# A change to a kernel

A Trainium2 kernel in raw Bass. Each change is traced through the code before it is run; then its result is given, and at the end why.

## The inputs

From the reference program:

~~~python
kernel_name = 'mk_adj_preln_d2_adj_r2_9c2e24'
_drawn_inputs = setup_inputs
def setup_inputs(seed: int=0):
    np.random.seed(seed)
    _w = jnp.asarray
    def _rec_inputs():
        import jax
        import jax.numpy as jnp
        _gk = jax.random.key(seed)
        x = -0.0005207 + 1.001 * jax.random.normal(jax.random.fold_in(_gk, 1), (4096, 128), jnp.float32)
        _w = (1.0 + jnp.arange(4096, dtype=jnp.float32)) ** (-0.5)
        _w = _w / _w.mean()
        _pij = jnp.clip(0.00390625 * _w[:, None] * _w[None, :], 0.0, 1.0)
        _a = jax.random.uniform(jax.random.fold_in(_gk, 2), (4096, 4096)) < _pij
        _a = jnp.logical_or(_a, jnp.eye(4096, dtype=bool))
        _af = _a.astype(jnp.float32)
        _af = _af * jax.random.uniform(jax.random.fold_in(_gk, 3), (4096, 4096), jnp.float32, 0.05, 1)
        adj = _af
        return (x, adj)
    x, adj = _rec_inputs()
    def _L0_gnn_setup():
        import jax, jax.numpy as jnp
        import numpy as np
        N = 4096
        D_IN = 128
        D_OUT = 128
        key = jax.random.key(seed)
        k1, k2, k3 = jax.random.split(key, 3)
        input = jax.random.normal(k1, (N, D_IN), dtype=jnp.float32)
        adjacencyMatrix = jax.random.uniform(k2, (N, N), dtype=jnp.float32)
        W = jax.random.normal(k3, (D_OUT, D_IN), dtype=jnp.float32) * (1.0 / np.sqrt(D_IN))
        return {'input': input, 'adjacencyMatrix': adjacencyMatrix, 'W': W}
    _L0_gnn_all = _L0_gnn_setup()
    _L0_gnn_in = {k: v for k, v in _L0_gnn_all.items() if k in ('W',)}
    del _L0_gnn_all
    def _L1_gnn_setup():
        import jax, jax.numpy as jnp
        import numpy as np
        N = 10000
        D = 128
        F = 128
        K = F // 8
        key = jax.random.key(seed)
        k1, k2, k3, k4, k5 = jax.random.split(key, 5)
        h = jax.random.normal(k1, (N, D), dtype=jnp.float32)
        adj = jax.random.uniform(k2, (N, N), dtype=jnp.float32)
        W1 = jax.random.normal(k3, (D, K), dtype=jnp.float32) * 0.05
        W2 = jax.random.normal(k4, (K, D, F), dtype=jnp.float32) * 0.05
        b = jax.random.normal(k5, (K, F), dtype=jnp.float32) * 0.05
        return {'h': h, 'adj': adj, 'W1': W1, 'W2': W2, 'b': b}
    _L1_gnn_all = _L1_gnn_setup()
    _L1_gnn_in = {k: v for k, v in _L1_gnn_all.items() if k in ('W1', 'W2', 'b')}
    del _L1_gnn_all
    return {'x': x, 'adj': adj, 'L0_gnn_W': _L0_gnn_in['W'], 'L1_gnn_W1': _L1_gnn_in['W1'], 'L1_gnn_W2': _L1_gnn_in['W2'], 'L1_gnn_b': _L1_gnn_in['b']}
def setup_inputs(seed=0):
    import zlib
    import numpy as np
    out = dict(_drawn_inputs(seed))
    spreads = {}
    factors = {}
    for name, (base, spread) in spreads.items():
        noise = np.random.default_rng([zlib.crc32(name.encode()), seed]).standard_normal(out[name].shape)
        drawn = base * np.exp(spread * noise) if base else spread * noise
        out[name] = jnp.asarray(drawn.astype(out[name].dtype))
    for name, factor in factors.items():
        out[name] = (out[name] * factor).astype(out[name].dtype)
    return out
~~~

## The kernel

This version passes the check below. Parts that the changes do not touch are left out, as marked.

~~~python
from contextlib import ExitStack
import concourse.bass as bass
from concourse import mybir
P = 128
ALU = mybir.AluOpType
ACT = mybir.ActivationFunctionType
F32 = mybir.dt.float32
F32R = mybir.dt.float32r
class Steps:
    def __init__(self, sem, base=0):
        self.sem, self.base, self.n = sem, base, 0
    def inc(self, instruction):
        instruction.then_inc(self.sem, 1)
        self.n += 1
    def wait(self, eng):
        eng.wait_ge(self.sem, self.base + self.n)
def two_graph_layers(nc, x_in, adj, adj_t, w_t, w1, w2, b, out):
    N, F = x_in.shape
    K = w1.shape[1]
    T = N // P
    CH = 512
    NC = N // CH
    G = CH // P
    E = 3
    TR = 15
    SPLIT = (0, 2, 4, 6)
    SB = 3
    RS = 4
    NS = 4
    KQ = CH // F
    Q = K // KQ
    UJ = 4
    NU = T // UJ
    EPS = 1e-5
    W2_STEP = 20
    X_LOADS = [(0, 4), (4, 16), (16, T)]
    X_LOTS = [(0, 4, 0, -1), (4, 16, 1, 1), (16, 24, 2, 13), (24, T, 2, 17)]
    assert F == P and NC == 8 and NU == 8
    with ExitStack() as ctx:
        def sb(name, shape, dtype=F32):
            return ctx.enter_context(nc.sbuf_tensor(name, shape, dtype))
        def sem(name):
            return ctx.enter_context(nc.semaphore(name))
        def alloc(stack, name, shape, dtype=F32):
            return stack.enter_context(nc.sbuf_tensor(name, shape, dtype))
        xs = sb("xs", [P, N])
        tail_sum = sb("tail_sum", [P, CH])
        near = sb("near", [P, 4, P])
        strip_sum = sb("strip_sum", [P, P])
        part_blk = sb("part_blk", [P, 2, P])
# ... lines 51 to 72 left out
        PAIRS = (E + 1) * (E + 4) // 2
# ... lines 74 to 109 left out
        def far_of(k):
            n = (NC - 1 - E - k // G) * CH
            if n <= 0:
                return None
            if n == CH:
                return far0[:, (k % 2) * CH:(k % 2 + 1) * CH]
            return far1[:, 0:n] if k % 2 else far0[:, 0:n]
        FAR_TILES = (NC - 1 - E) * G
        ps = [ctx.enter_context(nc.psum_tensor(f"ps{i}", [P, CH], F32)) for i in range(8)]
# ... lines 119 to 122 left out
        def mix_bank(q, t):
            return ps[q + 2 * (t % 2)] if q >= 2 else ps[q]
        def scalar_banks(t):
            return [0] if t == 0 else [0, 1]
        s_x = [sem(f"x_landed{i}") for i in range(len(X_LOADS))]
# ... lines 128 to 130 left out
        s_ring = [sem(f"strip_landed{i}") for i in range(RS)]
        s_unit = [sem(f"unit_landed{i}") for i in range(NU)]
        s_const = sem("constants_set")
        s_natsum = sem("natural_part_summed")
        s_part = sem("part_block_ready")
        s_strip_read = sem("strip_read_by_vector")
# ... lines 137 to 149 left out
        s_v = sem("vector_steps")
# ... lines 151 to 185 left out
        adj_u = adj_t.rearrange("(u j p) i -> u p j i", j=UJ, p=P)
        def tile(buf, t):
            return buf[:, t * P:(t + 1) * P]
        def held_slot(J, c):
            d = J - c
            assert 0 <= d <= E
            before = sum(e + 2 for e in range(d + 1, E + 1))
            return before + (c + (1 if d == E else 0)) % (d + 2)
        def moving(j):
            J = j // G
            return list(range(0, max(0, J - E))) + list(range(J + 1, NC))
        SPARE = {}
# ... lines 198 to 200 left out
        def in_ring(j):
            return 0 if j in SPARE else len(moving(j))
        def ring_slot(j, c):
            if j in SPARE:
                return SPARE[j][moving(j).index(c)]
            return (sum(in_ring(i) for i in range(j)) + moving(j).index(c)) % TR
        def place(j, slot, n=1):
            memory = held[:, :, :, :].rearrange("p a g i -> p (a g) i") if j in SPARE else strips
            return memory[:, slot:slot + n, :]
        def chunk_of(j, c):
            if c in moving(j):
                return place(j, ring_slot(j, c)).rearrange("p c i -> p (c i)")
            return held[:, held_slot(j // G, c), j % G, :]
        def block_of(j, i):
            return chunk_of(j, i // G)[:, (i % G) * P:(i % G + 1) * P]
        def ring_runs(j):
            runs = []
            for c in moving(j):
                slot = ring_slot(j, c)
                if runs and runs[-1][0] + runs[-1][2] == c and runs[-1][1] + runs[-1][2] == slot:
                    runs[-1][2] += 1
                else:
                    runs.append([c, slot, 1])
            return runs
        def strip_loads(j):
            loads = [(place(j, slot, n), c * CH, (c + n) * CH) for c, slot, n in ring_runs(j)]
            J, jj = j // G, j % G
            if jj < G - 1:
                loads.append((held[:, held_slot(J, J), jj, (jj + 1) * P:CH], (j + 1) * P, (J + 1) * CH))
            return loads
        def near_groups(k):
            return range(k // G, min(k // G + E, NC - 1) + 1)
        def free_after(j):
            end = sum(in_ring(i) for i in range(j + 1))
            return max(i + 1 for i in range(-1, j)
                       if i < 0 or (in_ring(i) and in_ring(j) and sum(in_ring(m) for m in range(i)) < end - TR))
        def landed(loads, k, every):
            return 16 * sum(len(loads(i)) for i in range(k % every, k + 1, every))
        def at(buf, start, size):
            return buf[:, bass.ds(start, size)]
        @block.sync
        def _(sp):
            def load_rows(k):
                c = k // G
                if k >= NS:
                    sp.wait_ge(s_part, k - NS + 1)
                if k % G == 0 and c >= 2:
                    sp.wait_ge(s_step, (c - 1) * G)
                    sp.wait_ge(s_strip_read, (c - 1) * G)
                for J in near_groups(k):
                    first = k % G if J == c else 0
                    sp.dma_start(held[:, held_slot(J, c), first:G, (k % G) * P:(k % G + 1) * P],
                                 adj_t[(J * G + first) * P:(J + 1) * CH, k * P:(k + 1) * P].rearrange(
                                     "(j p) i -> p j i", p=P)).then_inc(s_near[k % NS], 16)
                if k < FAR_TILES:
                    if k >= 2:
                        sp.wait_ge(s_natsum, k - 1)
                    sp.dma_start(far_of(k), adj[k * P:(k + 1) * P, (c + E + 1) * CH:N]).then_inc(s_far[k % 2], 16)
            def load_x(i):
                a, b = X_LOADS[i]
                sp.dma_start(xs[:, a * F:b * F].rearrange("p (t f) -> p t f", f=F),
                             x_in[a * P:b * P, :].rearrange("(t p) f -> p t f", p=P)).then_inc(s_x[i], 16)
            def load_strip(j):
                used = max(free_after(j), j - RS + 1)
                if used > 0:
                    sp.wait_ge(s_step, used)
                    sp.wait_ge(s_strip_read, used)
                for dst, a, b in strip_loads(j):
                    sp.dma_start(dst, adj_t[j * P:(j + 1) * P, a:b]).then_inc(s_ring[j % RS], 16)
            load_rows(0)
            load_x(0)
            load_strip(0)
            load_rows(1)
            load_x(1)
            for k in range(1, T):
                if k + 1 < T:
                    load_rows(k + 1)
                if k + 1 == FAR_TILES - G:
                    sp.wait_ge(s_natsum, FAR_TILES - G)
                    load_x(2)
                load_strip(k)
            def load_unit(c, u):
                sp.dma_start(unit[u].rearrange("p (j i) -> p j i", j=UJ),
                             adj_u[u][:, :, bass.ds(c * CH, CH)]).then_inc(s_unit[u], 16)
            sp.wait_ge(s_step, T)
            sp.wait_ge(s_strip_read, T)
            for u in range(NU):
                load_unit(0, u)
            with sp.Fori(1, NC) as c:
                for u in range(NU):
                    sp.wait_ge(s_lo, c * NU + (u + 1 - NU))
                    load_unit(c, u)
            sp.wait_ge(s_out, 16 * NC)
        @block.gpsimd
        def _(pool):
            nc.gpsimd.memset(eps[:, :], EPS).then_inc(s_const, 1)
            nc.gpsimd.memset(zero[:, :], 0.0).then_inc(s_const, 1)
            nc.gpsimd.memset(w1_hi[:, K:P].bitcast(F32), 0.0).then_inc(s_const, 1)
            nc.gpsimd.memset(w1_lo[:, K:P].bitcast(F32), 0.0).then_inc(s_const, 1)
            nc.gpsimd.memset(ones[:, :], 1.0).then_inc(s_const, 1)
            nc.gpsimd.memset(ident[:, :], 0.0).then_inc(s_const, 1)
            pool.wait_ge(s_const, 6)
            nc.gpsimd.affine_select(out=ident[:, :], in_=ident[:, :], compare_op=ALU.not_equal, fill=1.0, base=0,
                                    pattern=[[-1, P]], channel_multiplier=1).then_inc(s_const, 1)
            def split_low(k, q):
                n = k * len(SPLIT) + q
                pool.wait_ge(s_split_hi, n + 1)
                nc.gpsimd.tensor_tensor(chunk_lo[:, n % SB, :], chunk_of(k, SPLIT[q]),
                                        chunk_hi[:, n % SB, :].bitcast(F32), ALU.subtract).then_inc(s_split_lo, 1)
            for k in range(T):
                split_low(k, 0)
                split_low(k, 1)
                pool.wait_ge(s_feat, 2 * (k + 1))
                nc.gpsimd.tensor_tensor(feat_lo[:, k % 2, :], feat[:, k % 2, :], feat_hi[:, k % 2, :].bitcast(F32),
                                        ALU.subtract).then_inc(s_feat_lo, 1)
                split_low(k, 2)
                split_low(k, 3)
            def merge(g, par, t, step):
                idx = g * G + t
                p, a = prods[:, t, :], accs[:, t, :]
                pool.wait_ge(s_bank[Q - 1], idx + 1)
                if len(scalar_banks(t)) > 1:
                    pool.wait_ge(s_bank[1], idx + 1)
                    step.inc(nc.gpsimd.tensor_tensor(a, a, p[:, CH:2 * CH], ALU.add))
                    step.wait(pool)
                step.inc(nc.gpsimd.tensor_tensor(a[:, 0:2 * F], a[:, 0:2 * F], a[:, 2 * F:4 * F], ALU.add))
                step.wait(pool)
                nc.gpsimd.tensor_tensor(tile(sums[:, par, :], t), a[:, 0:F], a[:, F:2 * F],
                                        ALU.add).then_inc(s_sum, 1)
            def low_part(g, par):
                pool.wait_ge(s_mixed_hi, g + 1)
                pool.sem_inc(s_pass, 1)
                dst = bass.ds(g * CH, CH)
                nc.gpsimd.tensor_tensor(mixed_lo[:, dst], sums[:, par, :], mixed_hi[:, dst].bitcast(F32),
                                        ALU.subtract).then_inc(s_mixed, 1)
            def group(g, par, step, low_before=True, sums_used=True):
                for t in range(G):
                    if t == 0 and sums_used:
                        pool.wait_ge(s_mixed, g - 1)
                    merge(g, par, t, step)
                    if t == 2 and low_before:
                        low_part(g - 1, 1 - par)
            per = 2 * sum(len(scalar_banks(t)) for t in range(G))
            step = Steps(s_pool)
            group(0, 0, step, low_before=False, sums_used=False)
            group(1, 1, step, sums_used=False)
            with pool.Fori(1, NC // 2) as it:
                step = Steps(s_pool, it * per)
                group(it * 2, 0, step)
                group(it * 2 + 1, 1, step)
                assert step.n == per
            low_part(NC - 1, 1)
        @block.scalar
        def _(act):
# ... lines 355 to 358 left out
            def sum_rows(k):
                act.wait_ge(s_far[k % 2], 16 * (k // 2 + 1))
                nc.scalar.activation(far_of(k), far_of(k), ACT.Copy,
                                     accum_out=natsum[:, k:k + 1]).then_inc(s_natsum, 1)
            def std_x(lot):
                n = X_LOTS[lot][1] - X_LOTS[lot][0]
                act.wait_ge(s_var, lot + 1)
                nc.scalar.activation(tmp[:, 0, 0:n], tmp[:, 4, 0:n], ACT.Sqrt, bias=zero[:, 0:1]).then_inc(s_std, 1)
            def split_high(k, q):
                n = k * len(SPLIT) + q
                if n >= SB:
                    step, q_before = divmod(n - SB, len(SPLIT))
                    if q_before == len(SPLIT) - 1:
                        act.wait_ge(s_step, step + 1)
                    elif step == T - 1:
                        act.wait_ge(s_done, SPLIT[q_before] + 1)
                    else:
                        act.wait_ge(s_split_used, step * (len(SPLIT) - 1) + q_before + 1)
                act.wait_ge(s_part, k + 1)
                act.wait_ge(s_ring[k % RS], landed(strip_loads, k, RS))
                nc.scalar.activation(chunk_hi[:, n % SB, :], chunk_of(k, SPLIT[q]), ACT.Copy).then_inc(s_split_hi, 1)
            std_x(0)
            sum_rows(0)
            for k in range(T):
                split_high(k, 0)
                act.wait_ge(s_rows, k + 1)
                nc.scalar.activation(root[:, k:k + 1], rows[:, k:k + 1], ACT.Sqrt,
                                     bias=zero[:, 0:1]).then_inc(s_root, 1)
                split_high(k, 1)
                act.wait_ge(s_coef, k + 1)
                if k >= 2:
                    act.wait_ge(s_step, k - 1)
                for dst in (feat, feat_hi):
                    nc.scalar.activation(dst[:, k % 2, :], tile(xs, k), ACT.Relu, scale=coef[:, k % 2, 0:1],
                                         bias=coef[:, k % 2, 1:2]).then_inc(s_feat, 1)
                for lot, (_, _, _, after) in enumerate(X_LOTS):
                    if k == after + 1 and lot > 0:
                        std_x(lot)
                split_high(k, 2)
                if k + 1 < FAR_TILES:
                    sum_rows(k + 1)
                split_high(k, 3)
                if k == FAR_TILES + 1:
                    act.wait_ge(s_natsum, FAR_TILES)
                    act.dma_start(w2_raw[:, :].rearrange("c (k f) -> c k f", f=F),
                                  w2.rearrange("k c f -> c k f")).then_inc(s_w, 16)
                if W2_STEP <= k < W2_STEP + Q:
                    cols = slice((k - W2_STEP) * CH, (k - W2_STEP + 1) * CH)
                    act.wait_ge(s_w, 64)
                    nc.scalar.activation(w2_hi[:, cols], w2_raw[:, cols], ACT.Copy).then_inc(s_w_split, 1)
                    if k == W2_STEP:
# ... lines 410 to 412 left out
            def leave_psum(c):
                if c < NC - 2:
                    act.wait_ge(s_done, c + 1)
                else:
                    act.wait_ge(s_step, T)
                nc.scalar.activation(prop_t[:, c * CH:(c + 1) * CH], total[c][:, :], ACT.Copy).then_inc(s_evac, 1)
            def pass_wait(semaphore, value):
                act.wait_ge(semaphore, value)
                act.sem_inc(s_passed, 1)
            def copy_group(g):
                pass_wait(s_y, g)
                nc.scalar.activation(prop_g[:, :], at(prop_t, g * CH, CH), ACT.Copy).then_inc(s_pg, 1)
            def std(g):
                act.wait_ge(s_var2, g + 1)
                nc.scalar.activation(tmp[:, 0, 0:G], tmp[:, 4, 0:G], ACT.Sqrt, bias=zero[:, 0:1]).then_inc(s_std2, 1)
            def normed(g, first=False):
                if not first:
                    act.wait_ge(s_tr, g)
                pass_wait(s_ln2, g + 1)
                for t in range(G):
                    nc.scalar.activation(tile(h2, t), at(xs, g * CH + t * P, P), ACT.Relu, scale=ln2[:, t, 0:1],
                                         bias=ln2[:, t, 1:2]).then_inc(s_h2, 1)
            def high_part(g, par, slot_used=True):
                act.wait_ge(s_tr, g + 1)
                if slot_used:
                    act.wait_ge(s_prod, (g - 1) * (Q * G))
                nc.scalar.activation(h2_hi[:, par, :], ps_t[:, :], ACT.Copy).then_inc(s_h2t, 1)
            def copy_node_t(g):
                pass_wait(s_nodeps, g + 1)
                nc.scalar.activation(node_t[:, bass.ds(g * CH, CH)], ps_node_t[0:K, :], ACT.Copy).then_inc(s_node_t, 1)
            def products(g, par, t, first=False):
                idx = g * G + t
                if not first:
                    act.wait_ge(s_sum, idx - G + 1)
                act.wait_ge(s_node, g + 1)
                for q in scalar_banks(t):
                    act.wait_ge(s_prod, g * (Q * G) + (t * Q + q + 1))
                    for kk in range(KQ):
                        k = q * KQ + kk
                        ins = nc.scalar.activation(prods[:, t, k * F:(k + 1) * F], mix_bank(q, t)[:, kk * F:(kk + 1) * F],
                                                   ACT.Copy, scale=node[:, par, t * K + k:t * K + k + 1])
                    ins.then_inc(s_bank[q], 1)
            def mixed_high(g, par):
                pass_wait(s_sum, (g + 1) * G)
                nc.scalar.activation(mixed_hi[:, bass.ds(g * CH, CH)], sums[:, par, :],
                                     ACT.Copy).then_inc(s_mixed_hi, 1)
            def group(g, par, first=False, more=2, slot_used=True):
                if more > 1:
                    copy_group(g + 2)
# ... lines 462 to 495 left out
            def activate(c, h):
                act.wait_ge(s_um, c * NU + NU)
                nc.scalar.activation(act2[:, h, :], ps[h][:, :], ACT.Relu).then_inc(s_relu, 1)
            def store(c):
                act.wait_ge(s_res, c + 1)
                act.dma_start(out.rearrange("(t p) f -> p t f", p=P)[:, bass.ds(c * G, G), :],
                              at(xs, c * CH, CH).rearrange("p (t f) -> p t f", f=F)).then_inc(s_out, 16)
            def chunk(c, h, first=False):
                for u in range(NU):
                    if not (first and u < 2):
# ... lines 506 to 524 left out
        def _(dve):
            v = Steps(s_v)
            def then(instruction, step):
                step.inc(instruction)
                step.wait(dve)
            def variance(st, n, step):
                total, gap, sq, var = tmp[:, 1, 0:n], tmp[:, 2, 0:n], tmp[:, 3, 0:n], tmp[:, 4, 0:n]
                step.inc(nc.vector.tensor_tensor(total, st[:, 0:n, 1], st[:, 0:n, 4], ALU.add))
                step.inc(nc.vector.tensor_tensor(gap, st[:, 0:n, 1], st[:, 0:n, 4], ALU.subtract))
                then(nc.vector.tensor_tensor(sq, st[:, 0:n, 2], st[:, 0:n, 5], ALU.add), step)
                then(nc.vector.tensor_scalar(sq, sq, 1.0 / F, EPS, ALU.mult, ALU.add), step)
                then(nc.vector.tensor_tensor(gap, gap, gap, ALU.mult), step)
                return nc.vector.scalar_tensor_tensor(out=var, in0=gap, scalar=0.25, in1=sq, op0=ALU.mult, op1=ALU.add)
            def inverse_root(square, rt, dst, s, step):
                then(nc.vector.reciprocal(dst, rt), step)
                then(nc.vector.tensor_tensor(s, dst, dst, ALU.mult), step)
                then(nc.vector.tensor_tensor(s, s, square, ALU.mult), step)
                then(nc.vector.tensor_scalar(s, s, -0.5, 1.5, ALU.mult, ALU.add), step)
                then(nc.vector.tensor_tensor(dst, dst, s, ALU.mult), step)
            def ln_scales(n, dst, step):
                rstd = tmp[:, 0, 0:n]
                inverse_root(tmp[:, 4, 0:n], tmp[:, 0, 0:n], tmp[:, 2, 0:n], tmp[:, 3, 0:n], step)
                rstd = tmp[:, 2, 0:n]
                step.inc(nc.vector.tensor_copy(dst[:, 0:n, 0], rstd))
                return nc.vector.scalar_tensor_tensor(out=dst[:, 0:n, 1], in0=tmp[:, 1, 0:n], scalar=-0.5, in1=rstd,
                                                      op0=ALU.mult, op1=ALU.mult)
            def norm_x(lot):
                a, b, load, _ = X_LOTS[lot]
                dve.wait_ge(s_x[load], 16)
                for t in range(a, b):
                    v.inc(nc.vector.bn_stats(stats[:, t, :], tile(xs, t)))
                v.wait(dve)
                variance(stats[:, a:b, :], b - a, v).then_inc(s_var, 1)
                dve.wait_ge(s_std, lot + 1)
                then(ln_scales(b - a, ln[:, a:b, :], v), v)
            def near_sum(k):
                c, jj = k // G, k % G
                cols = slice(jj * P, (jj + 1) * P)
                dve.wait_ge(s_near[k % NS], landed(near_groups, k, NS))
                own, *others = [held[:, held_slot(J, c), :, cols] for J in near_groups(k)]
                add = nc.vector.tensor_tensor
                if k >= 2:
                    v.inc(add(strip_sum[:, :], block_of(k - 1, k), tile(part, k), ALU.add))
                elif k == 1:
                    v.inc(nc.vector.tensor_copy(strip_sum[:, :], block_of(0, 1)))
                if not others:
                    v.inc(nc.vector.tensor_copy(near[:, jj:G, :], own[:, jj:G, :]))
                    if jj > 0:
                        v.inc(nc.vector.memset(near[:, 0:jj, :], 0.0))
                elif len(others) == 1:
                    v.inc(add(near[:, jj:G, :], own[:, jj:G, :], others[0][:, jj:G, :], ALU.add))
                    if jj > 0:
                        v.inc(nc.vector.tensor_copy(near[:, 0:jj, :], others[0][:, 0:jj, :]))
                else:
                    then(add(near[:, :, :], others[0], others[1], ALU.add), v)
                    for other in others[2:]:
                        then(add(near[:, :, :], near[:, :, :], other, ALU.add), v)
                    v.inc(add(near[:, jj:G, :], near[:, jj:G, :], own[:, jj:G, :], ALU.add))
                v.wait(dve)
                then(add(near[:, 0:2, :], near[:, 0:2, :], near[:, 2:4, :], ALU.add), v)
                if k >= 1:
                    then(add(near[:, 1, :], near[:, 1, :], strip_sum[:, :], ALU.add), v)
                if k >= 2:
                    dve.wait_ge(s_rowps, k - 1)
                return add(part_blk[:, k % 2, :], near[:, 0, :], near[:, 1, :], ALU.add)
            def add_strip(k):
                first = k + 2
                pieces = []
                if first // G == k // G:
                    pieces.append((first * P, (k // G + 1) * CH, chunk_of(k, k // G)[:, (first % G) * P:CH]))
                for c, slot, n in ring_runs(k):
                    if c > k // G:
                        a = max(c * CH, first * P)
                        src = place(k, slot, n).rearrange("p c i -> p (c i)")
                        if a < (c + n) * CH:
                            pieces.append((a, (c + n) * CH, src[:, a - c * CH:n * CH]))
                for a, b, src in pieces:
                    if k == 0:
                        v.inc(nc.vector.tensor_copy(part[:, a:b], src))
                    else:
                        v.inc(nc.vector.tensor_tensor(part[:, a:b], part[:, a:b], src, ALU.add))
            def degree(k):
                dve.wait_ge(s_rowps, k + 1)
                if k < FAR_TILES:
                    dve.wait_ge(s_natsum, k + 1)
                    nc.vector.tensor_tensor(rows[:, k:k + 1], psrow, natsum[:, k:k + 1], ALU.add).then_inc(s_rows, 1)
                else:
                    nc.vector.tensor_copy(rows[:, k:k + 1], psrow).then_inc(s_rows, 1)
                dve.wait_ge(s_root, k + 1)
                inverse_root(rows[:, k:k + 1], root[:, k:k + 1], deg[:, k:k + 1], dnew[:, 0:1], v)
                if k >= 2:
                    dve.wait_ge(s_feat, 2 * (k - 1))
                nc.vector.tensor_scalar(coef[:, k % 2, :], ln[:, k, :], deg[:, k:k + 1], None,
                                        ALU.mult).then_inc(s_coef, 1)
            near_sum(0).then_inc(s_part, 1)
            norm_x(0)
            degree(0)
            for k in range(T):
                dve.wait_ge(s_ring[k % RS], landed(strip_loads, k, RS))
                if k + 1 < T:
                    near_sum(k + 1).then_inc(s_part, 1)
                add_strip(k)
                dve.wait_ge(s_tail, k + 1)
                if k == 0:
                    nc.vector.tensor_copy(tail_sum[:, :], tail[:, :]).then_inc(s_tail_added, 1)
                else:
                    dve.wait_ge(s_tail_added, k)
                    nc.vector.tensor_tensor(tail_sum[:, :], tail_sum[:, :], tail[:, :], ALU.add)\
                        .then_inc(s_tail_added, 1)
                v.wait(dve)
                dve.wait_ge(s_part, min(k + 2, T))
                dve.sem_inc(s_strip_read, 1)
                if k + 1 < T:
                    degree(k + 1)
                for lot, (_, _, _, after) in enumerate(X_LOTS):
                    if k == after:
                        norm_x(lot)
                if W2_STEP + Q <= k < W2_STEP + 2 * Q:
                    cols = slice((k - W2_STEP - Q) * CH, (k - W2_STEP - Q + 1) * CH)
                    dve.wait_ge(s_w_split, Q + 1)
                    nc.vector.tensor_tensor(w2_lo[:, cols], w2_raw[:, cols], w2_hi[:, cols].bitcast(F32),
                                            ALU.subtract).then_inc(s_w_lo, 1)
                    if k == W2_STEP + Q:
                        nc.vector.tensor_tensor(w1_lo[:, 0:K], w1_raw[:, :], w1_hi[:, 0:K].bitcast(F32),
                                                ALU.subtract).then_inc(s_w_lo, 1)
            def leave_psum(c):
                dve.wait_ge(s_done, c + 1)
                nc.vector.tensor_copy(prop_t[:, c * CH:(c + 1) * CH], total[c][:, :]).then_inc(s_evacv, 1)
            def prep_x1(g, step):
                dve.wait_ge(s_y, g + 1)
                for t in range(G):
                    xt = at(xs, g * CH + t * P, P)
                    step.inc(nc.vector.scalar_tensor_tensor(out=xt, in0=tile(ps_y, t), scalar=at(deg, g * G + t, 1),
                                                            in1=xt, op0=ALU.mult, op1=ALU.add))
                step.wait(dve)
                dve.sem_inc(s_x1, 1)
            def prep_var(g, step):
                for t in range(G):
                    step.inc(nc.vector.bn_stats(stats[:, t, :], at(xs, g * CH + t * P, P)))
                step.wait(dve)
                variance(stats, G, step).then_inc(s_var2, 1)
            def prep_ln(g, step):
                dve.wait_ge(s_std2, g + 1)
                then(ln_scales(G, ln2, step), step)
                dve.sem_inc(s_ln2, 1)
            def prep_lo(g, par):
                dve.wait_ge(s_h2t, g + 1)
                nc.vector.tensor_tensor(h2_lo[:, par, :], ps_t[:, :], h2_hi[:, par, :].bitcast(F32),
                                        ALU.subtract).then_inc(s_h2t_lo, 1)
            def copy_node(g, par):
                dve.wait_ge(s_nodeps, g + 1)
                nc.vector.tensor_copy(node[:, par, :], ps_node[:, 0:G * K]).then_inc(s_node, 1)
            def combine(g, par, t, step, first=False):
                idx = g * G + t
                if not first:
# ... lines 680 to 683 left out
                for q in mine:
                    dve.wait_ge(s_prod, g * (Q * G) + (t * Q + q + 1))
                    for kk in range(KQ):
# ... lines 687 to 700 left out
                        else:
                            ins.then_inc(s_bank[q], 1)
            def group(g, par, step, first=False, more=2):
                combine(g, par, 0, step, first)
                combine(g, par, 1, step, first)
# ... lines 706 to 741 left out
            def add_back(c, h):
                dve.wait_ge(s_back, c + 1)
                nc.vector.tensor_tensor(at(xs, c * CH, CH), ps[2 + h][:, :], at(xs, c * CH, CH),
                                        ALU.add).then_inc(s_res, 1)
            def chunk(c, h, first=False):
                for u in range(NU):
                    if first and u == 0:
                        dve.wait_ge(s_prod, Q * T)
                    if first and u == 1:
                        dve.wait_ge(s_sum, T - G + 2)
                    dve.wait_ge(s_hi, c * NU + (u + 1))
                    nc.vector.tensor_tensor(adj_lo[u % 2][:, :], unit[u], adj_hi[u % 2][:, :].bitcast(F32),
                                            ALU.subtract).then_inc(s_lo, 1)
                    if u == 3 and not first:
                        add_back(c - 1, 1 - h)
# ... lines 757 to 763 left out
        def _(pe):
            pe.wait_ge(s_const, 7)
            def row_sum(k, slot):
                pe.wait_ge(s_part, k + 1)
                nc.tensor.matmul(psrow, part_blk[:, slot, :], ones[:, 0:1], start=True, stop=True)\
                    .then_inc(s_rowps, 1)
            def y_product(g, first=False, node_used=True):
                if not first:
                    pe.wait_ge(s_x1, g)
                    if node_used:
                        pe.wait_ge(s_node, g - 1)
                pe.wait_ge(s_pg, g + 1)
                for t in range(G):
                    ins = nc.tensor.matmul(tile(ps_y, t), tile(prop_g, t), w_ts[:, :], start=True, stop=True)
                ins.then_inc(s_y, 1)
            def three(dst, left, right, first=True, last=True):
                (lh, ll), (rh, rl) = left, right
                nc.tensor.matmul(dst, lh, rh, start=first, stop=False)
                nc.tensor.matmul(dst, lh, rl, start=False, stop=False)
                return nc.tensor.matmul(dst, ll, rh, start=False, stop=last)
            def step1(k):
                first, last = k == 0, k == T - 1
                whole = feat[:, k % 2, :]
                parts = feat_hi[:, k % 2, :], feat_lo[:, k % 2, :]
                pe.wait_ge(s_ring[k % RS], landed(strip_loads, k, RS))
                pe.wait_ge(s_feat, 2 * k + 1)
                nc.tensor.matmul(tail[:, :], whole, chunk_of(k, NC - 1), start=True, stop=True).then_inc(s_tail, 1)
                for c in range(NC - 1):
                    if c == 3 and not last:
                        pe.wait_ge(s_tail_added, k + 1)
                        row_sum(k + 1, (k + 1) % 2)
                    if c in SPLIT:
                        q = SPLIT.index(c)
                        n = k * len(SPLIT) + q
                        pe.wait_ge(s_feat_lo, k + 1)
                        pe.wait_ge(s_split_lo, n + 1)
                        ins = three(total[c][:, :], parts, (chunk_hi[:, n % SB, :], chunk_lo[:, n % SB, :]), first, last)
                        if q < len(SPLIT) - 1 and not last:
                            ins.then_inc(s_split_used, 1)
                    else:
                        ins = nc.tensor.matmul(total[c][:, :], whole, chunk_of(k, c), start=first, stop=last)
                    if last:
                        if c < NC - 2:
                            ins.then_inc(s_done, 1)
                        if c == 3:
                            y_product(0, first=True)
                ins.then_inc(s_step, 1)
            row_sum(0, 0)
            for k in range(T):
                step1(k)
            pe.wait_ge(s_w_lo, Q + 1)
            def transposes(g, first=False):
                if not first:
                    pe.wait_ge(s_node_t, g)
                pe.wait_ge(s_h2, (g + 1) * G)
                for t in range(G):
                    ins = nc.tensor.transpose(tile(ps_t, t), tile(h2, t), ident[:, :])
                ins.then_inc(s_tr, 1)
            def nodes(g, par, more=True):
                if more:
                    pe.wait_ge(s_x1, g + 2)
                pe.wait_ge(s_h2t_lo, g + 1)
                h = (h2_hi[:, par, :], h2_lo[:, par, :])
                for t in range(G):
                    three(ps_node[:, t * K:(t + 1) * K], [tile(x, t) for x in h], (w1_hi[:, 0:K], w1_lo[:, 0:K]))
                three(ps_node_t[:, :], (w1_hi[:, :], w1_lo[:, :]), h).then_inc(s_nodeps, 1)
            def mix_products(g, par, t, first=False):
                for q in range(Q):
                    if first and t == 0 and q == 0:
                        pe.wait_ge(s_evac, 3)
                        pe.wait_ge(s_evacv, 3)
                    back = 1 if q < 2 else 2
                    if not (first and t < back):
                        pe.wait_ge(s_bank[q], g * G + (t + 1 - back))
                    cols = slice(q * CH, (q + 1) * CH)
                    three(mix_bank(q, t)[:, :], (tile(h2_hi[:, par, :], t), tile(h2_lo[:, par, :], t)),
                          (w2_hi[:, cols], w2_lo[:, cols])).then_inc(s_prod, 1)
            def group(g, par, first=False, more=2):
                mix_products(g, par, 0, first)
                if more > 1:
                    y_product(g + 2)
                mix_products(g, par, 1, first)
                if more > 0:
                    transposes(g + 1)
                mix_products(g, par, 2)
                if more > 0:
                    nodes(g + 1, 1 - par, more > 1)
                mix_products(g, par, 3)
# ... lines 852 to 861 left out
            pe.wait_ge(s_node_t, NC)
            def back(c, h, bank_used=True):
                if bank_used:
                    pe.wait_ge(s_res, c - 1)
                pe.wait_ge(s_relu, c + 1)
                for t in range(G):
                    ins = nc.tensor.transpose(tile(ps[2 + h], t), tile(act2[:, h, :], t), ident[:, :])
                ins.then_inc(s_back, 1)
            def chunk(c, h, first=False, bank_used=True, bank_left=None):
                if bank_left is not None:
                    pe.wait_ge(bank_left, T)
# ... lines 873 to 897 left out
PREP = 4 + 4 + 5 + 5 + 2
def kernel(x, adj, L0_gnn_W, L1_gnn_W1, L1_gnn_W2, L1_gnn_b):
# ... lines 900 to 913 left out
    args = [nc.dram_tensor(n, a.shape, mybir.dt.from_np(a.dtype), kind="ExternalInput").ap() for n, a in arrays.items()]
    out = nc.dram_tensor("out", arrays["x"].shape, F32, kind="ExternalOutput").ap()
# ... lines 916 to 919 left out
~~~

## The check

Each version is built for the chip and then run in the instruction-level simulator with its race detector on. The run must end, and the outputs must be finite and agree with the reference within bounds. A version can fail by a data race, a semaphore race, a deadlock, NaN or inf, wrong values, a read of memory that it has not written, or a refusal by the build. The simulator fills memory that was never written with NaN and refuses most reads of bytes that still belong to an earlier tile.

## Change 1, to the kernel above

~~~diff
--- before.py
+++ after.py
@@ -238,6 +238,10 @@
             return 16 * sum(len(loads(i)) for i in range(k % every, k + 1, every))
         def at(buf, start, size):
             return buf[:, bass.ds(start, size)]
+        def load_x(eng, i):
+            a, b = X_LOADS[i]
+            eng.dma_start(xs[:, a * F:b * F].rearrange("p (t f) -> p t f", f=F),
+                          x_in[a * P:b * P, :].rearrange("(t p) f -> p t f", p=P)).then_inc(s_x[i], 16)
         @block.sync
         def _(sp):
             def load_rows(k):
@@ -256,10 +260,6 @@
                     if k >= 2:
                         sp.wait_ge(s_natsum, k - 1)
                     sp.dma_start(far_of(k), adj[k * P:(k + 1) * P, (c + E + 1) * CH:N]).then_inc(s_far[k % 2], 16)
-            def load_x(i):
-                a, b = X_LOADS[i]
-                sp.dma_start(xs[:, a * F:b * F].rearrange("p (t f) -> p t f", f=F),
-                             x_in[a * P:b * P, :].rearrange("(t p) f -> p t f", p=P)).then_inc(s_x[i], 16)
             def load_strip(j):
                 used = max(free_after(j), j - RS + 1)
                 if used > 0:
@@ -268,16 +268,13 @@
                 for dst, a, b in strip_loads(j):
                     sp.dma_start(dst, adj_t[j * P:(j + 1) * P, a:b]).then_inc(s_ring[j % RS], 16)
             load_rows(0)
-            load_x(0)
+            load_x(sp, 0)
             load_strip(0)
             load_rows(1)
-            load_x(1)
+            load_x(sp, 1)
             for k in range(1, T):
                 if k + 1 < T:
                     load_rows(k + 1)
-                if k + 1 == FAR_TILES - G:
-                    sp.wait_ge(s_natsum, FAR_TILES - G)
-                    load_x(2)
                 load_strip(k)
             def load_unit(c, u):
                 sp.dma_start(unit[u].rearrange("p (j i) -> p j i", j=UJ),
@@ -309,12 +306,11 @@
                                         chunk_hi[:, n % SB, :].bitcast(F32), ALU.subtract).then_inc(s_split_lo, 1)
             for k in range(T):
                 split_low(k, 0)
-                split_low(k, 1)
                 pool.wait_ge(s_feat, 2 * (k + 1))
                 nc.gpsimd.tensor_tensor(feat_lo[:, k % 2, :], feat[:, k % 2, :], feat_hi[:, k % 2, :].bitcast(F32),
                                         ALU.subtract).then_inc(s_feat_lo, 1)
-                split_low(k, 2)
-                split_low(k, 3)
+                for q in range(1, len(SPLIT)):
+                    split_low(k, q)
             def merge(g, par, t, step):
                 idx = g * G + t
                 p, a = prods[:, t, :], accs[:, t, :]
@@ -380,11 +376,10 @@
             std_x(0)
             sum_rows(0)
             for k in range(T):
-                split_high(k, 0)
                 act.wait_ge(s_rows, k + 1)
                 nc.scalar.activation(root[:, k:k + 1], rows[:, k:k + 1], ACT.Sqrt,
                                      bias=zero[:, 0:1]).then_inc(s_root, 1)
-                split_high(k, 1)
+                split_high(k, 0)
                 act.wait_ge(s_coef, k + 1)
                 if k >= 2:
                     act.wait_ge(s_step, k - 1)
@@ -394,10 +389,13 @@
                 for lot, (_, _, _, after) in enumerate(X_LOTS):
                     if k == after + 1 and lot > 0:
                         std_x(lot)
-                split_high(k, 2)
                 if k + 1 < FAR_TILES:
                     sum_rows(k + 1)
-                split_high(k, 3)
+                if k + 2 == FAR_TILES - G:
+                    act.wait_ge(s_natsum, FAR_TILES - G)
+                    load_x(act, 2)
+                for q in range(1, len(SPLIT)):
+                    split_high(k, q)
                 if k == FAR_TILES + 1:
                     act.wait_ge(s_natsum, FAR_TILES)
                     act.dma_start(w2_raw[:, :].rearrange("c (k f) -> c k f", f=F),
@@ -557,52 +555,62 @@
                 variance(stats[:, a:b, :], b - a, v).then_inc(s_var, 1)
                 dve.wait_ge(s_std, lot + 1)
                 then(ln_scales(b - a, ln[:, a:b, :], v), v)
-            def near_sum(k):
+            def strip_pieces(k):
+                first = k + 2
+                if first // G == k // G:
+                    yield first * P, (k // G + 1) * CH, chunk_of(k, k // G)[:, (first % G) * P:CH]
+                for c, slot, n in ring_runs(k):
+                    a = max(c * CH, first * P)
+                    if c > k // G and a < (c + n) * CH:
+                        yield a, (c + n) * CH, place(k, slot, n).rearrange("p c i -> p (c i)")[:, a - c * CH:n * CH]
+            def add_strip(k):
+                for a, b, src in strip_pieces(k):
+                    if k == 0:
+                        v.inc(nc.vector.tensor_copy(part[:, a:b], src))
+                    else:
+                        v.inc(nc.vector.tensor_tensor(part[:, a:b], part[:, a:b], src, ALU.add))
+                    yield
+            def near_sum(k, pieces):
                 c, jj = k // G, k % G
                 cols = slice(jj * P, (jj + 1) * P)
                 dve.wait_ge(s_near[k % NS], landed(near_groups, k, NS))
                 own, *others = [held[:, held_slot(J, c), :, cols] for J in near_groups(k)]
-                add = nc.vector.tensor_tensor
+                def add(dst, a, b, read_next=True):
+                    v.inc(nc.vector.tensor_tensor(dst, a, b, ALU.add))
+                    n = v.n
+                    next(pieces, None)
+                    if read_next:
+                        dve.wait_ge(v.sem, n)
+                if len(others) <= 1:
+                    if others:
+                        v.inc(nc.vector.tensor_tensor(near[:, jj:G, :], own[:, jj:G, :], others[0][:, jj:G, :], ALU.add))
+                    else:
+                        v.inc(nc.vector.tensor_copy(near[:, jj:G, :], own[:, jj:G, :]))
+                    if jj > 0 and others:
+                        v.inc(nc.vector.tensor_copy(near[:, 0:jj, :], others[0][:, 0:jj, :]))
+                    elif jj > 0:
+                        v.inc(nc.vector.memset(near[:, 0:jj, :], 0.0))
+                    for _ in pieces:
+                        pass
+                    v.wait(dve)
+                else:
+                    add(near[:, :, :], others[0], others[1])
+                    for other in others[2:]:
+                        add(near[:, :, :], near[:, :, :], other)
+                    add(near[:, jj:G, :], near[:, jj:G, :], own[:, jj:G, :])
+                    for _ in pieces:
+                        pass
+                add(near[:, 0:2, :], near[:, 0:2, :], near[:, 2:4, :], read_next=False)
                 if k >= 2:
-                    v.inc(add(strip_sum[:, :], block_of(k - 1, k), tile(part, k), ALU.add))
-                elif k == 1:
-                    v.inc(nc.vector.tensor_copy(strip_sum[:, :], block_of(0, 1)))
-                if not others:
-                    v.inc(nc.vector.tensor_copy(near[:, jj:G, :], own[:, jj:G, :]))
-                    if jj > 0:
-                        v.inc(nc.vector.memset(near[:, 0:jj, :], 0.0))
-                elif len(others) == 1:
-                    v.inc(add(near[:, jj:G, :], own[:, jj:G, :], others[0][:, jj:G, :], ALU.add))
-                    if jj > 0:
-                        v.inc(nc.vector.tensor_copy(near[:, 0:jj, :], others[0][:, 0:jj, :]))
-                else:
-                    then(add(near[:, :, :], others[0], others[1], ALU.add), v)
-                    for other in others[2:]:
-                        then(add(near[:, :, :], near[:, :, :], other, ALU.add), v)
-                    v.inc(add(near[:, jj:G, :], near[:, jj:G, :], own[:, jj:G, :], ALU.add))
-                v.wait(dve)
-                then(add(near[:, 0:2, :], near[:, 0:2, :], near[:, 2:4, :], ALU.add), v)
-                if k >= 1:
-                    then(add(near[:, 1, :], near[:, 1, :], strip_sum[:, :], ALU.add), v)
+                    v.wait(dve)
+                    add(strip_sum[:, :], block_of(k - 1, k), tile(part, k), read_next=False)
+                if k == 0:
+                    v.wait(dve)
+                    return nc.vector.tensor_tensor(part_blk[:, 0, :], near[:, 0, :], near[:, 1, :], ALU.add)
+                add(near[:, 1, :], near[:, 1, :], block_of(0, 1) if k == 1 else strip_sum[:, :])
                 if k >= 2:
                     dve.wait_ge(s_rowps, k - 1)
-                return add(part_blk[:, k % 2, :], near[:, 0, :], near[:, 1, :], ALU.add)
-            def add_strip(k):
-                first = k + 2
-                pieces = []
-                if first // G == k // G:
-                    pieces.append((first * P, (k // G + 1) * CH, chunk_of(k, k // G)[:, (first % G) * P:CH]))
-                for c, slot, n in ring_runs(k):
-                    if c > k // G:
-                        a = max(c * CH, first * P)
-                        src = place(k, slot, n).rearrange("p c i -> p (c i)")
-                        if a < (c + n) * CH:
-                            pieces.append((a, (c + n) * CH, src[:, a - c * CH:n * CH]))
-                for a, b, src in pieces:
-                    if k == 0:
-                        v.inc(nc.vector.tensor_copy(part[:, a:b], src))
-                    else:
-                        v.inc(nc.vector.tensor_tensor(part[:, a:b], part[:, a:b], src, ALU.add))
+                return nc.vector.tensor_tensor(part_blk[:, k % 2, :], near[:, 0, :], near[:, 1, :], ALU.add)
             def degree(k):
                 dve.wait_ge(s_rowps, k + 1)
                 if k < FAR_TILES:
@@ -616,14 +624,12 @@
                     dve.wait_ge(s_feat, 2 * (k - 1))
                 nc.vector.tensor_scalar(coef[:, k % 2, :], ln[:, k, :], deg[:, k:k + 1], None,
                                         ALU.mult).then_inc(s_coef, 1)
-            near_sum(0).then_inc(s_part, 1)
+            near_sum(0, iter(())).then_inc(s_part, 1)
             norm_x(0)
             degree(0)
+            dve.wait_ge(s_ring[0], landed(strip_loads, 0, RS))
+            near_sum(1, iter(())).then_inc(s_part, 1)
             for k in range(T):
-                dve.wait_ge(s_ring[k % RS], landed(strip_loads, k, RS))
-                if k + 1 < T:
-                    near_sum(k + 1).then_inc(s_part, 1)
-                add_strip(k)
                 dve.wait_ge(s_tail, k + 1)
                 if k == 0:
                     nc.vector.tensor_copy(tail_sum[:, :], tail[:, :]).then_inc(s_tail_added, 1)
@@ -631,11 +637,14 @@
                     dve.wait_ge(s_tail_added, k)
                     nc.vector.tensor_tensor(tail_sum[:, :], tail_sum[:, :], tail[:, :], ALU.add)\
                         .then_inc(s_tail_added, 1)
-                v.wait(dve)
-                dve.wait_ge(s_part, min(k + 2, T))
-                dve.sem_inc(s_strip_read, 1)
                 if k + 1 < T:
                     degree(k + 1)
+                if k + 2 < T:
+                    dve.wait_ge(s_ring[(k + 1) % RS], landed(strip_loads, k + 1, RS))
+                    near_sum(k + 2, add_strip(k)).then_inc(s_part, 1)
+                v.wait(dve)
+                dve.wait_ge(s_part, min(k + 3, T))
+                dve.sem_inc(s_strip_read, 1)
                 for lot, (_, _, _, after) in enumerate(X_LOTS):
                     if k == after:
                         norm_x(lot)
@@ -789,7 +798,7 @@
                 pe.wait_ge(s_feat, 2 * k + 1)
                 nc.tensor.matmul(tail[:, :], whole, chunk_of(k, NC - 1), start=True, stop=True).then_inc(s_tail, 1)
                 for c in range(NC - 1):
-                    if c == 3 and not last:
+                    if c == 1 and not last:
                         pe.wait_ge(s_tail_added, k + 1)
                         row_sum(k + 1, (k + 1) % 2)
                     if c in SPLIT:
~~~

### Trace

1. Hunks in order.
 - `load_x` moves out of the sync block and takes an engine; it touches `xs` and `s_x`.
 - Sync drops the third x load and its `s_natsum` wait.
 - Pool puts `feat_lo` after `split_low(k, 0)`, with q=1..3 behind it.
 - Scalar issues root, then `split_high(k, 0)`, the features, `sum_rows(k + 1)`, `load_x(act, 2)` at k=10, then q=1..3.
 - Vector: `add_strip` becomes a generator, interleaved into `near_sum(k, pieces)`. It touches `near`, `strip_sum`, `part`, `part_blk`, `s_v`.
 - Vector main loop: `near_sum(k + 2)` now runs in trip k, after `degree(k + 1)`, and the `s_strip_read` increment follows it.
 - Tensor: `row_sum(k + 1)` moves from c==3 to c==1.

2. Moved x load. FAR_TILES = (8-1-3)*4 = 16, so the removed wait was for `s_natsum` 12. On Scalar, `k + 2 == FAR_TILES - G` gives k=10, after `sum_rows(11)`, and the same wait for 12 travels with the load. Does `sum_rows(11)` get its data? Sync's `load_rows(11)` precedes `load_strip(10)` and waits for `s_part` 8 and `s_natsum` 10, both reached by earlier trips. `far_of(12..15)` has n=512 and uses `far0` only, so `far1` is finished with by then. Lot 2 is normalised at k=13 behind `s_x[2]` at 16. The layout of `far1` is in left-out lines; the wait that guarded the load is unchanged.

3. Split order on Scalar and Pool. Both produce q=0, then features, then 1, 2, 3, so counts n = 4k+q stay aligned. For k=1, q=0: n=4, n-SB=1, so the wait is for `s_split_used` at 2, raised by total[2] of step 0, which depends on nothing of step 1's features. Tensor's step 0 needs `s_feat_lo` 1 and `s_split_lo` 1 for c=0, both supplied. No cycle appears.

4. `row_sum(k + 1)` at c==1. It waits for `s_tail_added` k+1 and `s_part` k+2. Part block k+1 is now made in Vector trip k-1, or before the loop for block 1, so it exists. `degree(k + 1)` reads `psrow` before producing the coefficients that step k+1's features, and hence its tail product, need. The order of that bank holds.

5. Can the earlier `near_sum(k + 2)` starve? Trip k waits for strip k+1 and rows k+2, and only then raises `s_strip_read` to k+1. So `load_strip(k + 1)` must need at most k.
 - Moving counts per row are 7, 6, 5, 4 for groups 0 to 3, and 4 afterwards. With TR=15, and as if no row were in SPARE, j=2 ends at 21 and 21-15=6, so only i=0 qualifies: `free_after(2)` would be 1.
 - On the same footing, j=3: 28-15=13, i=1 at 7 qualifies: 2.
 - Likewise without SPARE, j=4: 34-15=19, i=2 at 14: 3. j=5: 40-15=25, i=3 at 21: 4. j=8: 57-15=42, i=6 at 40: 7. j=10: 67-15=52, i=7 at 46: 8.
 - Every value is at most j-1. SPARE entries are left out and not guessed. `load_rows(k + 2)` asks for `s_part` k-1, already met. No hang follows from these lines.

6. `part` order. In trip 0, `add_strip(0)` has first=2 and writes tile 2 onward; `near_sum(2, ...)` drains the generator, then executes `v.wait(dve)` before reading `tile(part, 2)`. Trip 1 updates `part` after trip 0's `v.wait`. At k=30 and 31 the strips have no pieces, so skipping the generator loses nothing. `part_blk` slot k%2 is rewritten only after `s_rowps` reaches k-1. These accesses are ordered.

7. Waits inside the new `add`. It takes `n = v.n`, issues one piece, then `dve.wait_ge(v.sem, n)`. Could the piece's increment satisfy n early? The Trainium skill describes VectorE's queue as strict FIFO, and increments come from that one engine, in order, so n stands for the add itself. With `read_next=False` there is no wait at all, so each such call needs its own successor examined.

8. k=1, called before the loop with `iter(())`. Group 0 has J = 0..3, so three others and the long branch. The own-block add waits. Then
 `add(near[:, 0:2, :], near[:, 0:2, :], near[:, 2:4, :], read_next=False)`
 issues with no wait. `if k >= 2` is false and `if k == 0` is false. The next Vector instruction is
 `add(near[:, 1, :], near[:, 1, :], block_of(0, 1) ...)`,
 which reads and rewrites `near[:, 1, :]`, just written. Does any other wait stand between? `next(pieces, None)` on the empty iterator issues nothing. So the write and the read sit back to back. The page on VectorE in the Trainium skill states that the pipeline drain does not make a same-engine read-after-write safe and that stale data was measured without a semaphore. The old line wrapped this add in `then(...)`, which waited.

9. k=2 and later. Here `v.wait(dve)` covers the `near[:, 0:2, :]` add. Next,
 `add(strip_sum[:, :], block_of(k - 1, k), tile(part, k), read_next=False)`
 issues without waiting, the generator being already drained, and the following instruction is `add(near[:, 1, :], near[:, 1, :], strip_sum[:, :])`. It reads `strip_sum` with nothing ordering it after the write. The old code issued the `strip_sum` add first and put `v.wait(dve)` plus a `then` before the reader. The same gap therefore occurs for k=2..31. For k=0 the branch has `v.wait(dve)` before the return, so that trip is sound.

10. Tail of `near_sum`. The `near[:, 1, :]` add uses the default `read_next=True`, so the `part_blk` add is ordered. The next `near_sum` overwrites `near` only after the main loop's `v.wait` and the `s_part` wait, so those pairs are covered.

11. Weighing. The x load, split order, strip ring and row-sum move all close. The missing waits of steps 8 and 9 are present on every schedule, and the first is met at `near_sum(1)`, before any strip reuse. The rest of this kernel waits on its own semaphores even between adjacent Vector operations, such as `dve.wait_ge(s_tail_added, k)`, in keeping with a detector that needs such an edge. The forecast is a data race on `near[:, 1, :]`, followed by the same kind on `strip_sum`.

Verdict before the run: it fails with a data race (chance of passing: 6 in 100).

### Result

The version failed with a data race.

~~~text
RaceCondition: Single-core race (core 0)
READ(near) without proper synchronization with prior op WRITE(near) which is DVE instruction #33, but this READ is only synchronized with DVE instructions through #32.
Prior Instruction I-2503 : DVE TensorTensor wait:S[vector_steps]>=28 out=[dt.float32@near_set:[[512, 128], [1, 256]]] in=[dt.float32@near_set:[[512, 128], [1, 256]], dt.float32@near_set+256:[[512, 128], [1, 256]]] op=AluOpType.add  update:S[vector_steps]++1
Current Instruction I-2504 : DVE TensorTensor out=[dt.float32@near_set+128:[[512, 128], [1, 128]]] in=[dt.float32@near_set+128:[[512, 128], [1, 128]], dt.float32@held_set+24704:[[28672, 128], [1, 128]]] op=AluOpType.add  update:S[vector_steps]++1
~~~

## Trying a fix

Step 8 found it: I-2503 is DVE instruction #33, writing `near[:, 0:2, :]` in `near_sum(1)`, and I-2504 reads `near[:, 1, :]`, synchronized only through #32. Step 9 names the twin on `strip_sum`. One `v.wait(dve)` before both readers must cover both.

~~~diff
--- before.py
+++ after.py
@@ -605,6 +605,6 @@
                     v.wait(dve)
                     add(strip_sum[:, :], block_of(k - 1, k), tile(part, k), read_next=False)
+                v.wait(dve)
                 if k == 0:
-                    v.wait(dve)
                     return nc.vector.tensor_tensor(part_blk[:, 0, :], near[:, 0, :], near[:, 1, :], ALU.add)
                 add(near[:, 1, :], near[:, 1, :], block_of(0, 1) if k == 1 else strip_sum[:, :])
~~~

The wait now counts the `near[:, 0:2, :]` add for k=0 and k=1, and the `strip_sum` add from k=2 on, before either is read. The inner wait still orders `part`. No increment is added, so `v.n` keeps its counts, and the wait needs only earlier Vector work. What remains is a second fault hidden by the early stop, in the moved x load or in the left-out SPARE placements. The traced orders close, so passing is likely. Chance of passing: 86 in 100.

The patched version passed the check.

The run confirms that the race on `near` is gone and that nothing behind it fails the check; the patched version was not run on a chip. The patch cures both gaps, gives up no overlap that was sound and leaves no other printed place to mend. The `strip_sum` gap was never reported by a run, so that there was such a gap rests on the code. "must cover both" is too strong: a separate wait for each would serve.

## Why change 1 failed

The deciding rule is the Trainium skill's VectorE page: the drain after an operation does not make a same-engine read-after-write safe. Before the change, `then(...)` waited after the `near[:, 0:2, :]` add, and `v.wait(dve)` followed the `strip_sum` add. On trn2 a `tensor_copy` that read the tail of a tile just written saw the writer's last columns stale. On a chip, too, nothing orders either pair here, but these readers start 128 columns before the writer's end, so that measurement does not show that they would read stale data, and neither pair was run on a chip.

The trace in hindsight. The forecast was right. Step 8 decided it: it named the exact pair.

Step 10 is false in "only after the main loop's `v.wait` and the `s_part` wait". `near_sum(1)` runs before the loop, and `near_sum(2)` runs in trip 0 ahead of that trip's waits. Those two overwrites are ordered by `degree(0)` and `degree(1)`, which wait for `s_rowps` at 1 and 2; `row_sum` raises those only after `s_part` reaches 1 and 2. From `near_sum(3)` on the quoted waits apply.

Step 11 gives a wrong example of a wait between adjacent Vector operations: the two `tail_sum` updates around `dve.wait_ge(s_tail_added, k)` are a trip apart, with `degree(k)` between them. The waits in `then(...)` are such waits.

Step 5 left the SPARE entries open; the patched version keeps that order, so they cause no failure in the check.

To carry over. When a change replaces an issue-and-wait helper on VectorE with one whose wait can be switched off, follow each unwaited write to its next reader in every branch, first trips included. A wait inside `if k >= 2` does nothing for k=1.
